# A change to a kernel

A Trainium2 kernel in raw Bass. Each change is traced through the code before it is run; then its result is given, and at the end why.

## The inputs

From the reference program:

~~~python
kernel_name = 'mk_seq_postln_d1_jaxref_r4_0ffbc5'
_drawn_inputs = setup_inputs
def setup_inputs(seed: int=0):
    np.random.seed(seed)
    _w = jnp.asarray
    def _L0_attn_setup():
        import math
        import jax, jax.numpy as jnp
        import numpy as np
        NUM_HEAD = 16
        EMB = 512
        HEAD_DIM = EMB // NUM_HEAD
        B, T = (2, 512)
        def get_slopes(n):
            start = 2 ** (-2 ** (-(math.log2(n) - 3)))
            return np.array([start * start ** i for i in range(n)], dtype=np.float32)
        key = jax.random.key(seed)
        ks = jax.random.split(key, 5)
        x = jax.random.normal(ks[0], (B, T, EMB), jnp.float32)
        def w(k, scale=0.02):
            return jax.random.normal(k, (EMB, EMB), jnp.float32) * scale
        return {'x': x, 'Wq': w(ks[1]), 'bq': jnp.zeros((EMB,), jnp.float32), 'Wk': w(ks[2]), 'bk': jnp.zeros((EMB,), jnp.float32), 'Wv': w(ks[3]), 'bv': jnp.zeros((EMB,), jnp.float32), 'Wo': w(ks[4], scale=0.02 / math.sqrt(24)), 'bo': jnp.zeros((EMB,), jnp.float32)}
    _L0_attn_in = _L0_attn_setup()
    def _L0_ffn_setup():
        import jax, jax.numpy as jnp
        import numpy as np
        D_MODEL = 512
        D_FF = 2048
        N_EXPERTS = 4
        B, S = (2, 512)
        key = jax.random.key(seed)
        ks = jax.random.split(key, 6)
        scale = 0.02
        return {'hidden_states': jax.random.normal(ks[0], (B, S, D_MODEL), dtype=jnp.float32), 'Wr': jax.random.normal(ks[1], (D_MODEL, N_EXPERTS), dtype=jnp.float32) * scale, 'br': jnp.zeros((N_EXPERTS,), dtype=jnp.float32), 'Wg': jax.random.normal(ks[2], (N_EXPERTS, D_MODEL, D_FF), dtype=jnp.float32) * scale, 'Wu': jax.random.normal(ks[3], (N_EXPERTS, D_MODEL, D_FF), dtype=jnp.float32) * scale, 'Wd': jax.random.normal(ks[4], (N_EXPERTS, D_FF, D_MODEL), dtype=jnp.float32) * scale}
    _L0_ffn_in = _L0_ffn_setup()
    _d = {'L0_attn_x': _L0_attn_in['x'], 'L0_attn_Wq': _L0_attn_in['Wq'], 'L0_attn_bq': _L0_attn_in['bq'], 'L0_attn_Wk': _L0_attn_in['Wk'], 'L0_attn_bk': _L0_attn_in['bk'], 'L0_attn_Wv': _L0_attn_in['Wv'], 'L0_attn_bv': _L0_attn_in['bv'], 'L0_attn_Wo': _L0_attn_in['Wo'], 'L0_attn_bo': _L0_attn_in['bo'], 'L0_ffn_Wr': _L0_ffn_in['Wr'], 'L0_ffn_br': _L0_ffn_in['br'], 'L0_ffn_Wg': _L0_ffn_in['Wg'], 'L0_ffn_Wu': _L0_ffn_in['Wu'], 'L0_ffn_Wd': _L0_ffn_in['Wd']}
    _x0 = _d['L0_attn_x']
    _d['L0_attn_x'] = jax.random.normal(jax.random.fold_in(jax.random.key(seed), 1), (4, 512, 512), dtype=_x0.dtype)
    del _x0
    return _d
def setup_inputs(seed=0):
    import zlib
    import numpy as np
    out = dict(_drawn_inputs(seed))
    spreads = {'L0_attn_bq': (0.0, 0.8),
     'L0_attn_bk': (0.0, 0.8),
     'L0_attn_bv': (0.0, 0.8),
     'L0_attn_bo': (0.0, 0.1),
     'L0_ffn_br': (0.0, 0.394)}
    factors = {'L0_attn_Wq': 8.0, 'L0_attn_Wk': 8.0, 'L0_attn_Wv': 4.601, 'L0_attn_Wo': 3.733}
    for name, (base, spread) in spreads.items():
        noise = np.random.default_rng([zlib.crc32(name.encode()), seed]).standard_normal(out[name].shape)
        drawn = base * np.exp(spread * noise) if base else spread * noise
        out[name] = jnp.asarray(drawn.astype(out[name].dtype))
    for name, factor in factors.items():
        out[name] = (out[name] * factor).astype(out[name].dtype)
    return out
~~~

## The kernel

This version passes the check below. Parts that the changes do not touch are left out, as marked.

~~~python
import math
from collections import deque
from contextlib import ExitStack
import numpy as np
import concourse.bass as bass
from concourse import mybir
F32 = mybir.dt.float32
F32R = mybir.dt.float32r
I32 = mybir.dt.int32
U32 = mybir.dt.uint32
ALU = mybir.AluOpType
ACT = mybir.ActivationFunctionType
AX_X = mybir.AxisListType.X
P = 128
# ... lines 15 to 24 left out
NS = NT + NE - 1
# ... lines 26 to 29 left out
EPS = 1e-5
# ... lines 31 to 58 left out
DOWN_AFTER = (8, 9)
PAIRS = [tuple(s for s in (s0, s0 + 1) if s < NS) for s0 in range(0, NS, 2)]
NPAIR = len(PAIRS)
# ... lines 62 to 94 left out
        self.number, self.bank, self.before, self.act_number = {}, {}, {}, {}
# ... lines 96 to 101 left out
    def add(self, job, banks, bank=None):
# ... lines 103 to 107 left out
        self.before[job] = self.used.get(bank)
# ... lines 109 to 117 left out
def make_plan():
# ... lines 119 to 193 left out
    for u in range(STEPS):
# ... lines 195 to 207 left out
        if u < WORK:
# ... lines 209 to 230 left out
            if step == KQ_STEP and 0 < g < NG - 1:
                if g == 1:
                    queue.extend([("K", 2), ("Q", 2), ("V", 1, 0)])
                else:
# ... lines 235 to 237 left out
                    queue.extendleft(reversed(first + [("K", g + 1), ("Q", g + 1)]))
# ... lines 239 to 266 left out
def build(nc, x, Wq, bq, Wk, bk, Wv, bv, Wo, bo, Wr, br, Wg, Wu, Wd,
# ... lines 268 to 273 left out
    with ExitStack() as ctx:
        ctx.enter_context(nc.allow_non_contiguous_dma(reason="small vectors laid across partitions"))
        def semaphore(name):
# ... lines 277 to 307 left out
        mhalf = keep.put("mhalf", [P, 2], F32)
        y_sum = keep.put("y_sum", [P, NPAIR], F32)
        y_mean = keep.put("y_mean", [P, NPAIR, 2], F32)
        y_mom = keep.put("y_mom", [P, NPAIR, 3], F32)
        y_var = keep.put("y_var", [P, NPAIR, 2], F32)
        y_rstd = keep.put("y_rstd", [P, NPAIR, 2], F32)
        y_shift = keep.put("y_shift", [P, NPAIR], F32)
# ... lines 315 to 358 left out
        before = early.put("before", [P, P], F32)
# ... lines 360 to 427 left out
        s_fst, s_fmv, s_fsq = semaphore("final_stats"), semaphore("final_moments"), semaphore("final_squares")
        s_fmean, s_fshift = semaphore("final_mean"), semaphore("final_shift")
        s_even, s_odd = semaphore("even_rows_done"), semaphore("odd_rows_done")
        s_fvar, s_frstd = semaphore("final_variance"), semaphore("final_rstd")
# ... lines 432 to 464 left out
        def sync(sp):
# ... lines 466 to 565 left out
            for c in range(NC):
                for pr in range(NPAIR):
# ... lines 568 to 575 left out
        def tensor(pe):
# ... lines 577 to 769 left out
            def up_pair(c, pr):
                idx = c * NPAIR + pr
                bank = banks[U_BANKS[idx % 3]]
                if c == 0:
                    for s in (PAIRS[pr] if pr == 0 else ()) + (PAIRS[pr + 1] if pr + 1 < NPAIR else ()):
# ... lines 775 to 782 left out
                for n, s in enumerate(PAIRS[pr]):
# ... lines 784 to 796 left out
            def transpose_pair(c, pr):
                idx = c * NPAIR + pr
# ... lines 799 to 802 left out
                for n in range(len(PAIRS[pr])):
                    mm = pe.transpose(bank[:, n * P:(n + 1) * P], h_tok[:, idx % 2, n, :], ident[:, :])
                mm.then_inc(s_hT, 1)
            def down_slot(c, s):
                idx = c * NS + s
                bank = banks[D_BANKS[idx % 3]]
                pe.wait_ge(s_hTlo, c * NPAIR + s // 2 + 1)
# ... lines 810 to 819 left out
            for c in range(NC - 1):
                for pr in range(NPAIR):
# ... lines 822 to 824 left out
                for s in range(NS):
                    down_slot(c, s)
                    if s == 1:
                        transpose_pair(c, NPAIR - 1)
            for pr in range(NPAIR):
# ... lines 830 to 832 left out
                for done_pr in DOWN_WITH.get(pr, ()):
                    for s in PAIRS[done_pr]:
                        down_slot(NC - 1, s)
            transpose_pair(NC - 1, NPAIR - 1)
            for pr in DOWN_AFTER:
                for s in PAIRS[pr]:
                    down_slot(NC - 1, s)
        def scalar(act):
# ... lines 841 to 923 left out
            def split_up(c, e):
                idx = c * NE + e
                act.wait_ge(s_upraw[idx % NUPS], 32 * (idx // NUPS + 1))
                if c:
                    act.wait_ge(s_up, c * NPAIR)
# ... lines 929 to 972 left out
            def row_squares(n):
# ... lines 974 to 977 left out
                act.activation(res[:, 0, :], x1_row(T0 + n), ACT.Square, scale=D ** -0.5, bias=y_mean[:, n, 1:2],
                               accum_out=y_mom[:, n, 2:3]).then_inc(s_lsq, 1)
# ... lines 980 to 1002 left out
            def gate_pair(c, pr):
                idx, m = c * NPAIR + pr, len(PAIRS[pr])
# ... lines 1005 to 1009 left out
            def transposed_pair(c, pr):
                idx, m = c * NPAIR + pr, len(PAIRS[pr])
# ... lines 1012 to 1016 left out
            def final_squares(pr):
                if len(PAIRS[pr]) == 2:
                    s = PAIRS[pr][1]
# ... lines 1020 to 1023 left out
                    act.activation(squares[:, :], y[:, s, :], ACT.Square, scale=D ** -0.5, bias=y_mean[:, pr, 1:2],
                                   accum_out=y_mom[:, pr, 2:3]).then_inc(s_fsq, 1)
            def final_row(pr):
                if len(PAIRS[pr]) == 2:
                    s = PAIRS[pr][1]
                    act.wait_ge(s_frstd, pr + 1)
                    act.activation(y_shift[:, pr:pr + 1], y_mean[:, pr, 0:1], ACT.Copy,
                                   scale=y_rstd[:, pr, 1:2]).then_inc(s_fshift, 1)
                    act.wait_ge(s_fshift, pr + 1)
                    act.activation(y[:, s, :], y[:, s, :], ACT.Identity, scale=y_rstd[:, pr, 1:2],
                                   bias=y_shift[:, pr:pr + 1]).then_inc(s_odd, 1)
            for c in range(NC):
                for pr in range(NPAIR):
                    if c == 0:
                        for s in (PAIRS[pr] if pr == 0 else ()) + (PAIRS[pr + 1] if pr + 1 < NPAIR else ()):
# ... lines 1039 to 1056 left out
                for s in range(NS if c + 1 < NC else 0):
                    if s % 3 == 0 and s // 3 < NE:
                        split_up(c + 1, s // 3)
                    if s == 1:
                        transposed_pair(c, NPAIR - 1)
            transposed_pair(NC - 1, NPAIR - 1)
            for pr in DOWN_WITH[NPAIR - 1]:
                final_squares(pr)
            for pr in DOWN_WITH[NPAIR - 1]:
                final_row(pr)
            for pr in DOWN_AFTER:
                final_squares(pr)
            for pr in DOWN_AFTER:
                final_row(pr)
        def vector(dve):
# ... lines 1072 to 1145 left out
            def unit_masked(u):
# ... lines 1147 to 1154 left out
                dve.tensor_tensor(blocks, blocks, causal[:, :].unsqueeze(1).to_broadcast([P, len(starts), P]),
# ... lines 1156 to 1209 left out
            step(dve.tensor_tensor(rt(EQ), logits[:, :, :], mx.unsqueeze(2).to_broadcast([P, NT, NE]), ALU.is_equal))
            step(dve.tensor_tensor(rt(DIFF), logits[:, :, :], mx.unsqueeze(2).to_broadcast([P, NT, NE]), ALU.subtract))
            assert steps[0] == R_DIFF
            step(dve.tensor_tensor(rt(POS), rt(EQ), hot_order[:, :].unsqueeze(1).to_broadcast([P, NT, NE]), ALU.mult))
            step(dve.tensor_reduce(taken, rt(POS), AX_X, ALU.max))
            step(dve.tensor_tensor(hot_pad[:, NT - 1:, :], rt(POS), taken.unsqueeze(2).to_broadcast([P, NT, NE]), ALU.is_equal))
# ... lines 1216 to 1226 left out
            step(dve.tensor_tensor(full, count.unsqueeze(2).to_broadcast([P, NE, NT]),
                                   small[:, C_FULL:C_FULL + NT].unsqueeze(1).to_broadcast([P, NE, NT]), ALU.is_gt))
# ... lines 1229 to 1234 left out
            step(dve.tensor_tensor(rt(POS), banks[0][:, 0:NT * NE].rearrange("p (t e) -> p t e", e=NE),
                                   begins.unsqueeze(1).to_broadcast([P, NT, NE]), ALU.add))
# ... lines 1237 to 1240 left out
            step(dve.tensor_tensor(inside[:, :, :], position.unsqueeze(2).to_broadcast([P, NT, SW + 1]),
                                   small[:, C_FIRST:C_FIRST + SW + 1].unsqueeze(1).to_broadcast([P, NT, SW + 1]), ALU.is_ge))
# ... lines 1243 to 1246 left out
            step(dve.tensor_tensor(placed[:, :, 0, :], inside[:, :, 0:SW],
                                   small[:, C_TOKEN:C_TOKEN + NT].unsqueeze(2).to_broadcast([P, NT, SW]), ALU.mult))
            assert steps[0] == R_LANE
            for n in range(QT):
                tiles = slice(n * NB, (n + 1) * NB)
                dve.tensor_tensor(lane_hot[:, tiles, :], small[:, C_LANE:C_LANE + P].unsqueeze(1).to_broadcast([P, NB, P]),
                                  lane_of[:, tiles].unsqueeze(2).to_broadcast([P, NB, P]), ALU.is_equal).then_inc(s_route, 1)
# ... lines 1254 to 1258 left out
            step(dve.tensor_tensor(past, small[:, C_SLOT:C_SLOT + NS].unsqueeze(2).to_broadcast([P, NS, NE - 1]),
                                   ends[:, 0:NE - 1].unsqueeze(1).to_broadcast([P, NS, NE - 1]), ALU.is_ge))
# ... lines 1261 to 1277 left out
                dve.tensor_tensor(down_w[1][:, e, :], down_raw[:, idx % NDS, :], down_w[0][:, e, :].bitcast(F32),
                                  ALU.subtract).then_inc(s_dlo, 1)
            def gate_pair(c, pr):
                idx, m = c * NPAIR + pr, len(PAIRS[pr])
                gu = banks[U_BANKS[idx % 3]][:, 0:m * 2 * P].rearrange("p (s g f) -> p s g f", s=m, g=2)
                dve.wait_ge(s_silu, idx + 1)
                if idx >= 2:
                    dve.wait_ge(s_hT, idx - 1)
                for n, s in enumerate(PAIRS[pr]):
                    hh = dve.scalar_tensor_tensor(h_tok[:, idx % 2, n, :], gu[:, n, 1, :], row_weight[:, s:s + 1],
                                                  silu[:, idx % 2, n, :], ALU.mult, ALU.mult)
                hh.then_inc(s_h, 1)
            def transposed_pair(c, pr):
                idx, m = c * NPAIR + pr, len(PAIRS[pr])
                dve.wait_ge(s_hThi, idx + 1)
                dve.tensor_tensor(hT_lo[:, 2 * pr:2 * pr + m, :].rearrange("p s f -> p (s f)"),
                                  banks[T_BANKS[idx % 2]][:, 0:m * P],
                                  hT_hi[:, 2 * pr:2 * pr + m, :].rearrange("p s f -> p (s f)").bitcast(F32),
                                  ALU.subtract).then_inc(s_hTlo, 1)
            def add_down(c, s):
                idx = c * NS + s
                dve.wait_ge(s_down, idx + 1)
                if c:
                    dve.wait_ge(s_y, idx - NS + 1)
                dve.tensor_tensor(y[:, s, :], banks[D_BANKS[idx % 3]][:, :], y[:, s, :], ALU.add).then_inc(s_y, 1)
            def final_pair(pr):
                c = NC - 1
                for s in PAIRS[pr]:
                    idx = c * NS + s
                    if s % 2 == 0:
                        add_down(c, s)
                    else:
                        dve.wait_ge(s_down, idx + 1)
                        dve.wait_ge(s_y, idx - NS + 1)
                        dve.tensor_tensor_reduce(out=y[:, s, :], in0=banks[D_BANKS[idx % 3]][:, :], in1=y[:, s, :],
                                                 scale=1.0, scalar=0.0, op0=ALU.add, op1=ALU.add,
                                                 accum_out=y_sum[:, pr:pr + 1]).then_inc(s_y, 1)
                s = PAIRS[pr][0]
                dve.wait_ge(s_y, c * NS + s + 1)
                dve.bn_stats(stats[:, pr % 2, :], y[:, s, :]).then_inc(s_fst, 1)
                dve.wait_ge(s_fst, pr + 1)
                dve.bn_aggr(y_mom[:, pr, 0:2], stats[:, pr % 2, :]).then_inc(s_fmv, 1)
            def final_row(pr):
                s = PAIRS[pr][0]
                dve.wait_ge(s_frstd, pr + 1)
                dve.tensor_scalar(y[:, s, :], y[:, s, :], y_mom[:, pr, 0:1], y_rstd[:, pr, 0:1],
                                  ALU.subtract, ALU.mult).then_inc(s_even, 1)
            for c in range(NC):
                for pr in range(NPAIR):
                    if c == 0:
                        for s in (PAIRS[pr] if pr == 0 else ()) + (PAIRS[pr + 1] if pr + 1 < NPAIR else ()):
                            split_rows(s)
                    if pr < 2 and c == NC - 1:
                        split_down(c, 2 * pr)
                        split_down(c, 2 * pr + 1)
                    gate_pair(c, pr)
                    if pr >= 1:
                        transposed_pair(c, pr - 1)
                    if pr < NE and c < NC - 1:
                        split_down(c, pr)
                    if c == NC - 1:
                        for done_pr in DOWN_WITH.get(pr - 1, ()):
                            final_row(done_pr)
                        for done_pr in DOWN_WITH.get(pr, ()):
                            final_pair(done_pr)
                for s in range(NS if c + 1 < NC else 0):
                    if s == 0:
                        dve.wait_ge(s_uphi, (c + 1) * NE * KT + 1)
                        dve.tensor_tensor(up_w[1][0][:, 0, :],
                                          up_raw[:, (c + 1) * NE % NUPS, 0, :, :].rearrange("p g f -> p (g f)"),
                                          up_w[0][0][:, 0, :].bitcast(F32), ALU.subtract).then_inc(s_uplo_dve, 1)
                    add_down(c, s)
                    if s == 1:
                        transposed_pair(c, NPAIR - 1)
            transposed_pair(NC - 1, NPAIR - 1)
            for pr in DOWN_AFTER:
                final_pair(pr)
                for done_pr in DOWN_WITH[NPAIR - 1] if pr == DOWN_AFTER[0] else ():
                    final_row(done_pr)
            for pr in DOWN_AFTER:
# ... lines 1358 to 1363 stand in the diff
            pool.memset(hot_pad[:, :, :].bitcast(F32), 0.0).then_inc(s_set, 1)
            pool.wait_ge(s_set, 1)
            for n in range(2):
                for j in range(QT):
                    pool.tensor_copy(v[:, n, j, :, HD], ones[:, 0:2 * GH]).then_inc(s_vones, 1)
            def scale_q(part):
                cols = columns(WQ, part)
                pool.wait_ge(s_w[WQ, part], 16)
                pool.tensor_tensor(w_raw[:, WQ, :, cols], w_raw[:, WQ, :, cols],
                                   qscale[:, cols].unsqueeze(1).to_broadcast([P, KT, cols.stop - cols.start]),
                                   ALU.mult).then_inc(s_wq, 1)
            def split_weight(n):
                cols = columns(n, 1)
                pool.wait_ge(s_whi, w_count[n, 1])
                pool.tensor_tensor(w_lo[n][:, :, cols], w_raw[:, n, :, cols], w_hi[n][:, :, cols].bitcast(F32),
                                   ALU.subtract).then_inc(s_wlo1, 1)
            pool.wait_ge(s_qscale, 16)
            scale_q(0)
            pool.wait_ge(s_const, 16 * 4)
            pool.tensor_tensor(bias_col[:, 1, :], bias_col[:, 1, :], small[:, C_QSCALE:C_QSCALE + KT],
                               ALU.mult).then_inc(s_bq, 1)
            for h in range(NH):
                pool.tensor_scalar(key_bias[:, h, :], small[:, C_TOKEN:C_TOKEN + QT], -float(P + CENTRE), SLOPE[h],
                                   ALU.add, ALU.mult)
            pool.tensor_scalar(row_shift[:, :], small[:, C_TOKEN:C_TOKEN + 1], -float(P), float(P + CENTRE),
                               ALU.mult, ALU.add).then_inc(s_keyset, 1)
            scale_q(1)
            split_weight(WK)
            split_weight(WQ)
            split_weight(WV)
            pool.wait_ge(s_w[WO, 0], 16)
            pool.tensor_copy(w_hi[WO][:, :, :], w_raw[:, WO, :, :]).then_inc(s_wo_hi, 1)
            pool.wait_ge(s_wo_hi, 1)
            pool.tensor_tensor(w_lo[WO][:, :, :], w_raw[:, WO, :, :], w_hi[WO][:, :, :].bitcast(F32),
                               ALU.subtract).then_inc(s_wo, 1)
            pool.wait_ge(s_const2, 16 * 5)
            pool.tensor_copy(wr_split[:, :, 0, :], wr[:, :, :]).then_inc(s_wr_hi, 1)
            pool.wait_ge(s_wr_hi, 1)
            pool.tensor_tensor(wr_split[:, :, 1, :], wr[:, :, :], wr_split[:, :, 0, :].bitcast(F32),
                               ALU.subtract).then_inc(s_wr, 1)
            pool.wait_ge(s_set, 1)
            pool.tensor_copy(before_r[:, :], before[:, :])
            pool.tensor_copy(ones_r[:, :], ones[:, :]).then_inc(s_counting, 1)
            pool.wait_ge(s_ident, 16)
            pool.tensor_tensor(causal[:, :], before[:, :], ident[:, :], ALU.add).then_inc(s_summed, 1)
            pool.wait_ge(s_summed, 1)
            pool.tensor_scalar(causal[:, :], causal[:, :], -1.0, -MASKED, ALU.add, ALU.mult).then_inc(s_keyset, 1)
            pool.wait_ge(s_wlo, WV + 1)
            pool.wait_ge(s_wlo1, WV + 1)
            bv_cols = bias_col[:, 2, :].unsqueeze(2).to_broadcast([P, KT, P])
            pool.tensor_copy(oT_hi[:, :, :], bv_cols).then_inc(s_bv_hi, 1)
            pool.wait_ge(s_bv_hi, 1)
            pool.tensor_tensor(oT_lo[:, :, :], bv_cols, oT_hi[:, :, :].bitcast(F32), ALU.subtract).then_inc(s_bv, 1)
            def add_bias_to_x(b, j):
                if j == 0:
                    pool.wait_ge(s_side_dve, max(done("bv_wo", 0), xT_count[b]))
                pool.tensor_tensor(x_tok[:, (b + 1) % 2, j, :], x_tok[:, (b + 1) % 2, j, :], bo_row[:, :],
                                   ALU.add).then_inc(s_xbo, 1)
            def inverse_deviation(t):
                if t < T0:
                    pool.wait_ge(s_mv, t + 1)
                    variance = mv[:, t % 2, 1:2]
                else:
                    pool.wait_ge(s_lsq, t - T0 + 1)
                    variance = y_mom[:, t - T0, 2:3]
                pool.tensor_scalar(rstd[:, t % 2, 0:1], variance, EPS, None, ALU.add).then_inc(s_var, 1)
                pool.wait_ge(s_var, t + 1)
                pool.tensor_tensor(rstd[:, t % 2, 1:2], rstd[:, t % 2, 0:1], mhalf[:, 0:1], ALU.pow).then_inc(s_rstd, 1)
            def head_values(hd):
                g, h = divmod(hd, GH)
                b, m = divmod(g, GPB)
                if hd == 0:
                    pool.wait_ge(s_wo, 1)
                    pool.wait_ge(s_counting, 1)
                pool.wait_ge(s_inv, hd + 1)
                pool.wait_ge(s_pvsum, hd + 1)
                if b >= 2 and g % GPB == 0 and h == 0:
                    pool.wait_ge(s_side, done("OT", (b - 2) * QT + QT - 1))
                pool.tensor_tensor(o_tok[:, b % 2, :, m * P + h * HD:m * P + (h + 1) * HD], pv_sum[:, hd % 2, :, :],
                                   row_inv[:, hd % 2, :].unsqueeze(2).to_broadcast([P, QT, HD]), ALU.mult).then_inc(s_o, 1)
            def unit_low(u):
                n = sum(width for _, _, width in key_spans(KEY_TILES[u % PER_HEAD]))
                pool.wait_ge(s_pThi, u + 1)
                pool.tensor_tensor(pT_lo[:, u % NP, 0:n], probs[:, u % NP, 0:n],
                                   pT_hi[:, u % NP, 0:n].bitcast(F32), ALU.subtract).then_inc(s_pTlo, 1)
            def split_up(c, e, parts=range(KT)):
                idx = c * NE + e
                for k in parts:
                    if c and e == 0 and k == 0:
                        continue
                    pool.wait_ge(s_uphi, idx * KT + k + 1)
                    pool.tensor_tensor(up_w[1][k][:, e, :], up_raw[:, idx % NUPS, k, :, :].rearrange("p g f -> p (g f)"),
                                       up_w[0][k][:, e, :].bitcast(F32), ALU.subtract).then_inc(s_uplo, 1)
            for u in range(STEPS):
                if LAG < u <= U + LAG:
                    unit_low(u - LAG - 1)
                if u in plan.moments_at:
                    inverse_deviation(plan.moments_at[u])
                for b in range(NB):
                    first = b * GPB * PER_GROUP - 1 if b else PER_GROUP
                    if first <= u < first + QT:
                        add_bias_to_x(b, u - first)
                for e, step in enumerate(UP_STEPS):
                    if 0 <= u - U + PER_GROUP - step < KT:
                        split_up(0, e, [u - U + PER_GROUP - step])
                if is_head_step(u, VL + PER_HEAD + 1):
                    head_values((u - VL - PER_HEAD - 1) // PER_HEAD)
            head_values(NB * NH - 1)
            split_up(0, NUPS)
            for t in range(T0, NT):
                inverse_deviation(t)
            for e in range(NUPS + 1, NE):
                split_up(0, e)
            pool.wait_ge(s_side, kqv_done)
            pool.memset(tile_counts[:, :, 0:NT // 2, :], 0.0).then_inc(s_zeros, 1)
            pool.wait_ge(s_route, R_COUNT)
            pool.wait_ge(s_zeros, 1)
            for n in range(4):
                a, b, back = n % 2, (n + 1) % 2, NT // 2 - 2 ** n
                if n:
                    pool.wait_ge(s_before, n)
                    pool.wait_ge(s_route, R_COUNT + 1)
                pool.tensor_tensor(tile_counts[:, b, NT // 2:, :], tile_counts[:, a, NT // 2:, :],
                                   tile_counts[:, a, back:back + NT, :], ALU.add).then_inc(s_before, 1)
            pool.wait_ge(s_route, R_PLACE)
            for n in range(2):
                pool.tensor_tensor(placed[:, :, 1 + n, :], inside[:, :, 0:SW],
                                   weight_split[:, n, :].bitcast(F32).unsqueeze(2).to_broadcast([P, NT, SW]),
                                   ALU.mult).then_inc(s_placed, 1)
            pool.wait_ge(s_route, R_ROWS)
            for t in range(NT - NX, NT):
                pool.wait_ge(s_x1[t % NX], x1_count(t))
            for s in range(NS):
                if s >= AHEAD:
                    pool.wait_ge(s_xsT, s - AHEAD + 1)
                pool.indirect_dma_start(
                    out=y[:, s, :], out_offset=None, in_=x1_dram,
                    in_offset=bass.IndirectOffsetOnAxis(ap=row_token[:, s:s + 1].bitcast(U32), axis=0),
                    bounds_check=NT * P - 1, oob_is_err=False).then_inc(s_rows[s], 16)
            def final_deviation(pr):
                m = len(PAIRS[pr])
                pool.wait_ge(s_fmv, pr + 1)
                if m == 2:
                    pool.wait_ge(s_fsq, pr + 1)
# ... lines 1508 to 1513 stand in the diff
                else:
                    pool.wait_ge(s_odd, s // 2 + 1)
                pool.indirect_dma_start(
                    out=out_rows, out_offset=bass.IndirectOffsetOnAxis(ap=out_token[:, s:s + 1].bitcast(U32), axis=0),
                    in_=y[:, s, :], in_offset=None, bounds_check=NT * P - 1,
                    oob_is_err=False).then_inc(s_out, 16)
            for c in range(1, NC):
                for e in range(NE):
# ... lines 1522 to 1533 stand in the diff
            pool.wait_ge(s_out, 16 * NS)
        block = ctx.enter_context(nc.Block())
        block.sync(sync)
        block.gpsimd(gpsimd)
        block.scalar(scalar)
        block.tensor(tensor)
        block.vector(vector)
_INS = ["x", "Wq", "bq", "Wk", "bk", "Wv", "bv", "Wo", "bo"]
_FFN = ["Wr", "br", "Wg", "Wu", "Wd"]
def constants():
    p, c = np.arange(P)[:, None], np.arange(SEQ)[None, :]
    dist = np.where(c - (SEQ - P) > p, MASKED, c - (SEQ - 1)).astype(np.float32)
    scale = np.array([1.0 / (math.sqrt(HD) * s) for s in slopes()], np.float32)
    per_col = np.repeat(scale, HD)
    small = np.zeros((P, N_SMALL), np.float32)
    small[:, C_FULL:C_FULL + NT] = np.arange(NT) * P
    small[:, C_SLOT:C_SLOT + NS] = np.arange(NS)
    small[:, C_TOKEN:C_TOKEN + NT] = np.arange(NT)[None, :] * P + p + 1
    small[:, C_FIRST:C_FIRST + SW + 1] = np.arange(SW + 1) * P
    small[:, C_LANE:C_LANE + P] = np.arange(P) - P
    small[:, C_QSCALE:C_QSCALE + KT] = per_col.reshape(KT, P).T
    return {
        "c_ident": np.eye(P, dtype=np.float32),
        "c_dist": dist,
        "c_before": (p < np.arange(P)[None, :]).astype(np.float32),
        "c_small": small,
        "c_qscale": np.broadcast_to(per_col, (P, D)).copy(),
    }
def kernel(**inputs):
    import concourse.bacc as _bacc
    from concourse.bass_utils import run_bass_kernel_spmd as _run
    nc = _bacc.Bacc("TRN2", target_bir_lowering=False, num_devices=1)
    arrays, args = {}, []
    named = [(n, inputs[f"L0_attn_{n}"]) for n in _INS] + [(n, inputs[f"L0_ffn_{n}"]) for n in _FFN]
    for name, a in named + list(constants().items()):
        a = np.ascontiguousarray(a)
        arrays[f"in_{name}_dram"] = a
        args.append(nc.dram_tensor(f"in_{name}_dram", a.shape, mybir.dt.from_np(a.dtype), kind="ExternalInput").ap())
    out = nc.dram_tensor("out_dram", (NB, SEQ, D), F32, kind="ExternalOutput").ap()
    build(nc, *args, out)
    r = _run(nc, [arrays], core_ids=[0])
    return r.results[0]["out_dram"]
~~~

## The check

Each version is built for the chip and then run in the instruction-level simulator with its race detector on. The run must end, and the outputs must be finite and agree with the reference within bounds. A version can fail by a data race, a semaphore race, a deadlock, NaN or inf, wrong values, a read of memory that it has not written, or a refusal by the build. The simulator fills memory that was never written with NaN and refuses most reads of bytes that still belong to an earlier tile. The race detector takes semaphore waits and drains, with what follows from them, as order. Queue order serves between TensorE's matmuls and transposes, except in the row-tile case below; on another engine it does not order a compute instruction's write after an earlier compute instruction's read, whatever the distance. It also counts as data races, when nothing orders them, two engines on one PSUM bank and 32-partition quadrant, reads included; two matmuls from different row tiles of one tiling mode into one bank and quadrant; and two Pool instructions in which different Q7 cores both read or both write the same 16 partitions, the cores being counted from each operand's start partition. A wait on an engine's compute instruction covers its earlier compute instructions. Most reads of SBUF or PSUM bytes last written under another tensor's name are refused, padding included.

## Change 1, to the kernel above

~~~diff
--- before.py
+++ after.py
@@ -1358,6 +1358,7 @@
                 final_row(pr)
         def gpsimd(pool):
             pool.memset(mhalf[:, :], -0.5)
+            pool.memset(y_mom[:, NPAIR - 1, 2:3], 1.0)
             pool.memset(ones[:, :], 1.0)
             for e in range(NE):
                 pool.memset(hot_order[:, e:e + 1], float(NE - e))
@@ -1508,6 +1509,14 @@
                 pool.tensor_scalar(y_var[:, pr, 0:m], y_mom[:, pr, 1:1 + m], EPS, None, ALU.add).then_inc(s_fvar, 1)
                 pool.wait_ge(s_fvar, pr + 1)
                 pool.tensor_tensor(y_rstd[:, pr, 0:m], y_var[:, pr, 0:m], mhalf[:, 0:m], ALU.pow).then_inc(s_frstd, 1)
+            def last_deviations():
+                a, b = DOWN_AFTER
+                pool.wait_ge(s_fmv, b + 1)
+                pool.wait_ge(s_fsq, a + 1)
+                pool.tensor_scalar(y_var[:, a:b + 1, 0:2], y_mom[:, a:b + 1, 1:3], EPS, None, ALU.add).then_inc(s_fvar, 1)
+                pool.wait_ge(s_fvar, a + 1)
+                pool.tensor_tensor(y_rstd[:, a:b + 1, 0:2], y_var[:, a:b + 1, 0:2],
+                                   mhalf[:, 0:2].unsqueeze(1).to_broadcast([P, 2, 2]), ALU.pow).then_inc(s_frstd, 2)
             def final_store(s):
                 if s % 2 == 0:
                     pool.wait_ge(s_even, s // 2 + 1)
@@ -1522,12 +1531,11 @@
                     split_up(c, e)
             for pr in range(DOWN_AFTER[0]):
                 final_deviation(pr)
-                for s in PAIRS[pr - 1] if pr else ():
-                    final_store(s)
-            for s in reversed(PAIRS[DOWN_AFTER[0] - 1]):
-                final_store(s)
-            for pr in DOWN_AFTER:
-                final_deviation(pr)
+                if pr:
+                    final_store(PAIRS[pr - 1][1])
+                final_store(PAIRS[pr][0])
+            final_store(PAIRS[DOWN_AFTER[0] - 1][1])
+            last_deviations()
             for pr in DOWN_AFTER:
                 for s in PAIRS[pr]:
                     final_store(s)
~~~

### Trace

**Step 1. The hunks in order.**
- H1, start of `gpsimd`: `pool.memset(y_mom[:, NPAIR - 1, 2:3], 1.0)`, one fp32 column.
- H2, new `last_deviations()`: reads `y_mom[:, 8:10, 1:3]`, writes `y_var` and `y_rstd` `[:, 8:10, 0:2]`; touches `s_fmv`, `s_fsq`, `s_fvar` (+1) and `s_frstd` (+2).
- H3, store loop: each pair's even row is stored one trip earlier, the order around slots 14 and 15 changes, and `final_deviation(8)` and `(9)` give way to `last_deviations()`.

**Step 2. Sizes.** Four batches of 512 rows in tiles of 128 give NT = 16. With NE = 4, NS = 16 + 4 - 1 = 19 and NPAIR = 10. `PAIRS[8]` is (16, 17) and `PAIRS[9]` is (18,), so `a, b = 8, 9`. `y_mom` is [P, 10, 3]; `y_var` and `y_rstd` are [P, 10, 2]. Slices 8:10 are inside all of them.

**Step 3. Who writes each column read by the merged add?**
- `y_mom[:, 8, 1]`: `dve.bn_aggr(y_mom[:, pr, 0:2], ...)`, `s_fmv` 9.
- `y_mom[:, 8, 2]`: ACT `accum_out=y_mom[:, pr, 2:3]`, `s_fsq` 9. Pairs 0 to 8 have two members, so nine increments exist and the wait `a + 1` = 9 is exactly the last.
- `y_mom[:, 9, 1]`: `bn_aggr`, `s_fmv` 10, matched by `b + 1`.
- `y_mom[:, 9, 2]`: `final_squares(9)` is skipped by `len(PAIRS[pr]) == 2`, so only the H1 memset fills it. Without H1 this would be an unwritten read.

**Step 4. Is the memset ordered before that read?** The Trainium skill (GPSIMD Engine Reference) says consecutive Pool instructions are no barrier between Q7 cores. Here both sides start at partition 0, and `pool.wait_ge(s_set, 1)` waits on a later Pool memset, which covers this one. `bn_aggr` writes columns 0:2 only. `row_squares(n)` uses `y_mom[:, n, 2:3]` with n = t - T0; T0 is left out. Even if n reached 9, the last value would be another finite variance in an unused lane. The memset value gives 1 + EPS to the power -0.5, finite. `y_rstd[:, 9, 1]` is used by nobody, since ACT's `final_row` skips pair 9.

**Step 5. Operands.** The `tensor_scalar` takes [P, 2, 2] to [P, 2, 2] in SBUF, fp32. `mhalf[:, 0:2].unsqueeze(1).to_broadcast([P, 2, 2])` gives a zero-step middle dimension; both columns of `mhalf` hold -0.5. Pool already runs `ALU.pow` and broadcast second inputs. No PSUM operand occurs. The partition dimension is untouched.

**Step 6. Semaphore values.** `final_deviation` runs for 0 to 7, leaving `s_fvar` = 8 and `s_frstd` = 8. The merged add makes `s_fvar` 9, and `wait_ge(s_fvar, a + 1)` wants 9, so the pow reads completed data. The pow moves `s_frstd` from 8 to 10. ACT `final_row(8)` and DVE `final_row(8)` want 9, DVE `final_row(9)` wants 10; one jump meets all of them, and every byte of `y_rstd` they read is written by that instruction. Is +2 legal on a compute instruction? The Trainium skill's overview lists compute semaphores as incremented by 1, against 16 for DMA. It states no refusal of another amount, and no printed builder check settles it. This stays the open build risk.

**Step 7. Does the merged wait close a cycle?** `last_deviations` needs DVE's `final_pair(9)`. DVE order at the end: `transposed_pair(9)`, `final_pair(8)`, `final_row` of `DOWN_WITH[9]`, `final_pair(9)`, then rows 8 and 9. The middle rows belong to pairs up to 7, wanting `s_frstd` at most 8, already given by `final_deviation(7)`. `final_pair(9)` otherwise waits on `s_down` from PE. ACT `final_squares(8)` comes after its `final_row` of `DOWN_WITH[9]`, wanting at most 8. ACT and DVE both wait on 9 only after publishing what Pool needs. No cycle at the end.

**Step 8. Do earlier even stores close a cycle in the loop?**
- First trip: deviation 0, then `final_store(0)` waiting `s_even` 1, from DVE `final_row(0)`, which needs `s_frstd` 1, already given.
- Middle trip, pr = 4: deviation 4, store 7 (`s_odd` 4), store 8 (`s_even` 5).
- Last, pr = 7: deviation 7, store 13, store 14 (`s_even` 8), then store 15 (`s_odd` 8).

The new constraint is that deviation p + 1 follows DVE `final_row(p)`. With one pair per `DOWN_WITH` entry, DVE runs `final_row(p)` before `final_pair(p + 1)`, which deviation p + 1 needed anyway. If an entry held two pairs, p and p + 1, DVE's row p would come one trip later, after `gate_pair`, which waits on ACT's `s_silu`. A cycle would need ACT to wait for deviation p + 1 before that gate or before its `transposed_pair` of the same trip.

`DOWN_WITH` and ACT's lines 1039 to 1056 are left out. For the last entry the cycle is absent: DVE reaches those rows after `transposed_pair(9)`, whose ACT part precedes ACT's final rows, and after `final_pair(8)`, fed by PE.

**Step 9. Data of the earlier stores.** Store 0 now precedes `final_deviation(1)`. It reads `y[:, 0, :]` after `s_even` 1, and `out_token`, a routing result. The writer line is left out; if it is DVE's, the preceding `wait_ge(s_fmv, 1)` covers all earlier DVE work. ACT's in-place pass touches only odd slots.

**Step 10. Store count.** The loop stores 0, then (1, 2), up to (13, 14); next comes 15; the tail adds 16, 17 and 18. That is 19 stores, each once, matching `s_out` at `16 * NS`. Only the total is waited on in the printed lines. Top-1 placement gives each token one slot, so the order between stores does not change the result.

**Step 11. Weighing.** No printed line yields a race, an unwritten read or a wrong value. The riskiest new access is the read of `y_mom[:, 9, 2]`, closed by the H1 memset and `pool.wait_ge(s_set, 1)`. Remaining doubts are the +2 increment and the unseen ACT order under multi-pair `DOWN_WITH` entries. The version is expected to pass.

Verdict before the run: it passes the check (chance of passing: 85 in 100).

### Result

The version passed the check. It also gave the right result on a Trainium2 chip.

## Why change 1 passed

A near version read memory that it had not written, or went out of bounds:

~~~text
RuntimeError: Attempt to read data for sbuf tensor y_mom_70 (id: 27) accessed memory that's partially uninitialized
~~~

From that version to this one:

~~~diff
--- before.py
+++ after.py
@@ -1359,4 +1359,5 @@
         def gpsimd(pool):
             pool.memset(mhalf[:, :], -0.5)
+            pool.memset(y_mom[:, NPAIR - 1, 2:3], 1.0)
             pool.memset(ones[:, :], 1.0)
             for e in range(NE):
~~~

The place that could most easily have broken is the merged `tensor_scalar`, which reads `y_mom[:, a:b + 1, 1:3]` with a = 8, b = 9. Three of its four columns have late writers: `bn_aggr` fills `[:, 8, 1]` and `[:, 9, 1]`, covered by `pool.wait_ge(s_fmv, b + 1)`, and the ACT `accum_out` fills `[:, 8, 2]`, covered by `pool.wait_ge(s_fsq, a + 1)`. The fourth, `[:, 9, 2]`, has no writer in the final phase, because pair 9 is `(18,)` and `final_squares` acts only when `len(PAIRS[pr]) == 2`. The old `final_deviation` sliced `1:1 + m`, so with m = 1 it never read that column.

The added `pool.memset(y_mom[:, NPAIR - 1, 2:3], 1.0)` supplies it. The later `pool.wait_ge(s_set, 1)` rests on a later Pool compute instruction and so covers the memset, by the check's stated rule that a wait on an engine's compute instruction covers its earlier compute instructions.

The near version differs by exactly this memset and stopped with `y_mom_70` "partially uninitialized". The message names the tensor, not the instruction. The memset fills only `[:, 9, 2]` and alone removes the fault, so the unwritten part was that column, and among the printed reads only the merged add takes it without an earlier write of its own. That also indicates that the ACT `row_squares` writes do not reach that column. The deciding rule, no read of unwritten memory, comes from the check and the message.

The trace in hindsight. Steps 3 and 4 decided it: they name `[:, 9, 2]` as the one column without a late writer and close it with the memset and the `s_set` wait. Recounted: 8 + 1 = 9 on `s_fvar`, 8 + 2 = 10 on `s_frstd`, 19 stores. The pass settles the doubt of step 6, that the build might refuse `then_inc(s_frstd, 2)`, and the possible cycle of step 8 for this schedule. The near run answers step 4's question about `row_squares`: column 9 is not reached. Steps 4, 8 and 9 rested partly on left-out lines (`T0`, `DOWN_WITH`, ACT's loop, the writer of `out_token`).

To carry over. When separate per-item instructions are merged into one rectangular slice, check each element that the old, narrower slices skipped for the short last item, and find its writer and the wait that covers it.
